# A change to a kernel

A Trainium2 kernel in Tile for eight cores. Each change is traced through the code before it is run; then its result is given, and at the end why.

## The inputs

From the reference program:

~~~python
kernel_name = 'mk_seq_preln_d2_jaxref_r8_7f50ee'
~~~

The reference program's inputs, by name, type and shape, before any split over the cores:

~~~text
L0_attn_x: bfloat16 [2, 512, 256]
L0_attn_Wq: bfloat16 [256, 256]
L0_attn_bq: bfloat16 [256]
L0_attn_Wk: bfloat16 [256, 256]
L0_attn_bk: bfloat16 [256]
L0_attn_Wv: bfloat16 [256, 256]
L0_attn_bv: bfloat16 [256]
L0_attn_Wo: bfloat16 [256, 256]
L0_attn_bo: bfloat16 [256]
L0_ffn_gate_w: bfloat16 [8, 256]
L0_ffn_w_gate: bfloat16 [8, 256, 176]
L0_ffn_w_up: bfloat16 [8, 256, 176]
L0_ffn_w_down: bfloat16 [8, 176, 256]
L0_ffn_sw_gate: bfloat16 [256, 704]
L0_ffn_sw_up: bfloat16 [256, 704]
L0_ffn_sw_down: bfloat16 [704, 256]
L0_ffn_shared_gate_w: bfloat16 [256, 1]
L1_attn_Wqkv: bfloat16 [256, 768]
L1_attn_bqkv: bfloat16 [768]
L1_attn_Wout: bfloat16 [256, 256]
L1_attn_bout: bfloat16 [256]
L1_attn_slopes: bfloat16 [16]
L1_ffn_router_w: bfloat16 [256, 8]
L1_ffn_gate_w: bfloat16 [8, 256, 512]
L1_ffn_up_w: bfloat16 [8, 256, 512]
L1_ffn_down_w: bfloat16 [8, 512, 256]
~~~

## The kernel

This version passes the check below.

~~~python
import concourse.bass as bass
import concourse.tile as tile
from concourse import mybir
F32 = mybir.dt.float32
F16 = mybir.dt.float16
BF = mybir.dt.bfloat16
I32 = mybir.dt.int32
U32 = mybir.dt.uint32
ACT = mybir.ActivationFunctionType
OP = mybir.AluOpType
X = mybir.AxisListType.X
GROUPS = [list(range(8))]
EPS = 1e-5
LO, HI = 1e-18, 1e30
def input_shard_spec():
    return {"L0_attn_x": ("core_a", None, None)}
def kernel(tc, ins, outs):
    nc = tc.nc
    with (
        tc.sbuf_pool(name="sb", bufs=1) as sb,
        tc.sbuf_pool(name="wk", bufs=3) as wk,
        tc.psum_pool(name="ps", bufs=2) as ps,
        nc.allow_low_precision("fp16 activations"),
        nc.allow_non_contiguous_dma("small strided loads"),
    ):
        body = Body(tc, nc, sb, wk, ps, ins, outs)
        with tc.manual_schedule():
            body.run()
class Body:
    def __init__(self, tc, nc, sb, wk, ps, ins, outs):
        self.tc, self.nc, self.sb, self.wk, self.ps, self.ins, self.outs = tc, nc, sb, wk, ps, ins, outs
        self.n = 0
    def t(self, shape, dt, name):
        return self.sb.tile(shape, dt, name=name, tag=name)
    def w(self, shape, dt, tag, bufs=None):
        self.n += 1
        return self.wk.tile(shape, dt, name=f"{tag}_{self.n}", tag=tag, bufs=bufs)
    def bank(self, shape=(128, 4, 128), dt=F32):
        self.n += 1
        return self.ps.tile(list(shape), dt, name=f"bk_{self.n}", tag="bk", bufs=4)
    def one(self, shape=(128, 512), dt=F32):
        self.n += 1
        return self.ps.tile(list(shape), dt, name=f"one_{self.n}", tag="one", bufs=2)
    def misc(self, shape=(128, 512), dt=F32):
        self.n += 1
        return self.ps.tile(list(shape), dt, name=f"misc_{self.n}", tag="misc", bufs=2)
    def memz(self, eng, t, shape_f32):
        eng.memset(t, 0.0)
    def warm(self, n, cols=512):
        if not n:
            return
        p = self.misc()
        for _ in range(n):
            self.nc.tensor.matmul(p[:, 0:cols], lhsT=self.junk[:, 0:128], rhs=self.junk[:, 0:cols], start=True, stop=True)
    def ln_stat(self):
        nc = self.nc
        st = self.w([128, 6], F32, "bnst", 2)
        nc.vector.bn_stats(out=st[:], in_=self.acc[:])
        mv = self.w([128, 2], F32, "bnmv", 2)
        nc.vector.bn_aggr(out=mv[:], in_=st[:])
        ve = self.w([128, 1], F32, "bnve", 2)
        nc.vector.tensor_scalar_add(ve[:], mv[:, 1:2], EPS)
        rs = self.w([128, 1], F32, "bnrs", 2)
        nc.gpsimd.tensor_tensor(out=rs[:], in0=ve[:], in1=self.mhalf[:, 0:1], op=OP.pow)
        return mv, rs
    def ln_T(self, name, mv, rs, want_lo=True):
        nc = self.nc
        xn = self.t([128, 256], F32, "xn" + name)
        nc.vector.tensor_scalar(out=xn[:], in0=self.acc[:], scalar1=mv[:, 0:1], scalar2=rs[:], op0=OP.subtract, op1=OP.mult)
        pt = self.misc([128, 2, 128], F32)
        for k in range(2):
            nc.tensor.transpose(pt[:, k, :], xn[:, k * 128:(k + 1) * 128], self.id32[:])
        hT = self.t([128, 2, 128], F16, "hT" + name)
        nc.scalar.activation(out=hT[:], in_=pt[:], func=ACT.Copy)
        if not want_lo:
            return hT, None
        lT = self.t([128, 2, 128], F16, "lT" + name)
        nc.vector.tensor_tensor(out=lT[:], in0=pt[:], in1=hT[:], op=OP.subtract)
        return hT, lT
    def router(self, n, hT, lT, wr):
        pr = self.misc([128, n])
        for i, x in enumerate((hT, lT)):
            for k in range(2):
                self.nc.tensor.matmul(pr[:], lhsT=x[:, k, :], rhs=wr[:, k, :], start=(i + k == 0), stop=(i + k == 2))
        return pr
    def run(self):
        nc, tc, ins, t = self.nc, self.tc, self.ins, self.t
        x = ins["L0_attn_x"]
        xt = t([128, 4, 256], BF, "xt")
        for i in range(2):
            (nc.sync, nc.scalar)[i].dma_start(
                out=xt[:, 2 * i:2 * i + 2, :], in_=x[0, i * 256:(i + 1) * 256, :].rearrange("(t p) c -> p t c", p=128)
            )
        wnat = {}
        def load_nat(eng, k):
            wnat[k] = t([128, 2, 256], BF, "nat" + k)
            eng.dma_start(out=wnat[k][:], in_=ins["L0_attn_" + k].rearrange("(o p) c -> p o c", p=128))
        load_nat(nc.sync, "Wk")
        load_nat(nc.scalar, "Wq")
        load_nat(nc.sync, "Wv")
        brow = t([4, 128], BF, "brow")
        for i, k in enumerate(("bq", "bk")):
            nc.sync.dma_start(out=brow[2 * i:2 * i + 2, :], in_=ins["L0_attn_" + k].rearrange("(g p) -> g p", p=128))
        brow1 = t([8, 4, 32], BF, "brow1")
        nc.vector.memset(brow1[:], 0.0)
        self.junk = t([128, 512], F16, "junk")
        nc.vector.memset(self.junk[:].bitcast(F32), 0.0)
        def load_brow(eng, tl, r, nm, off):
            eng.dma_start(
                out=tl[4 * r:4 * r + 4, :, 0:16], in_=ins[nm][off:off + 256].rearrange("(g j d) -> g j d", g=4, j=4)
            )
        pid = nc.sync.partition_id()
        own_sp = pid & 3
        scr = t([128, 1], F32, "scr")
        nc.vector.memset(scr[:], 0.0)
        nc.scalar.activation(out=scr[:], in_=scr[:], func=ACT.Exp)
        id32 = self.id32 = t([128, 128], F32, "id32")
        nc.gpsimd.memset(id32[:], 1.0)
        one1 = t([128, 1], F32, "one1")
        nc.gpsimd.memset(one1[:], 1.0)
        self.mhalf = t([128, 4], F32, "mhalf")
        nc.gpsimd.memset(self.mhalf[:], -0.5)
        nc.gpsimd.affine_select(out=id32[:], in_=id32[:], pattern=[[1, 128]], compare_op=OP.is_equal, fill=0.0, base=0, channel_multiplier=-1)
        wT = {}
        idb = t([128, 128], BF, "idb")
        idh = self.idh = t([128, 128], F16, "idh")
        nc.vector.tensor_copy(out=idb[:], in_=id32[:])
        nc.vector.tensor_copy(out=idh[:], in_=id32[:])
        mask = t([128, 8], F32, "mask")
        nc.gpsimd.memset(mask[:], 1.0)
        nc.gpsimd.affine_select(out=mask[:], in_=mask[:], pattern=[[-16, 8]], compare_op=OP.is_ge, fill=0.0, base=0, channel_multiplier=1)
        nc.gpsimd.affine_select(out=mask[:], in_=mask[:], pattern=[[16, 8]], compare_op=OP.is_ge, fill=0.0, base=15, channel_multiplier=-1)
        blk = t([128, 4], F32, "blk")
        nc.gpsimd.tensor_tensor(out=blk[:], in0=mask[:, 0:8:2], in1=mask[:, 1:8:2], op=OP.add)
        vaug = t([128, 4, 16, 17], F16, "vaug")
        nc.gpsimd.memset(vaug[:, :, :, 16:17], 1.0)
        xh = t([128, 4, 256], F16, "xh")
        xT = t([128, 2, 512], F16, "xT")
        bst = t([128, 4, 6], F32, "bst")
        bmv = t([128, 4, 2], F32, "bmv")
        brs = t([128, 4], F32, "brs")
        bve = t([128, 4], F32, "bve")
        def stat(i):
            nc.vector.bn_stats(out=bst[:, i, :], in_=xt[:, i, :])
        def aggr(i):
            nc.vector.bn_aggr(out=bmv[:, i, :], in_=bst[:, i, :])
        def rstd(a):
            nc.vector.tensor_scalar_add(bve[:, a:a + 2], bmv[:, a:a + 2, 1], EPS)
            nc.gpsimd.tensor_tensor(out=brs[:, a:a + 2], in0=bve[:, a:a + 2], in1=self.mhalf[:, 0:2], op=OP.pow)
        def norm(i):
            nc.vector.tensor_scalar(
                out=xh[:, i, :], in0=xt[:, i, :], scalar1=bmv[:, i, 0:1], scalar2=brs[:, i:i + 1], op0=OP.subtract, op1=OP.mult
            )
        self.warm(8)
        own_pe = nc.tensor.partition_id() & 3
        def wtrans(k):
            pt = self.one([128, 2, 2, 128], BF)
            for o in range(2):
                for c in range(2):
                    nc.tensor.transpose(pt[:, c, o, :], wnat[k][:, o, c * 128:(c + 1) * 128], idb[:])
            return pt
        stat(0), stat(1), aggr(0), aggr(1), rstd(0)
        stat(2), stat(3), aggr(2), aggr(3), rstd(2)
        for k in ("Wk", "Wq"):
            pt = wtrans(k)
            wT[k] = t([128, 2, 256], BF, "T" + k)
            nc.scalar.activation(out=wT[k][:], in_=pt[:].rearrange("p c o q -> p c (o q)"), func=ACT.Copy, scale=0.25 if k == "Wq" else 1.0)
        norm(0), norm(1)
        pxt = [self.misc([128, 2, 256], F16) for _ in range(2)]
        def xtr(i):
            for k in range(2):
                nc.tensor.transpose(pxt[i // 2][:, k, i % 2 * 128:i % 2 * 128 + 128], xh[:, i, k * 128:(k + 1) * 128], idh[:])
        xtr(0), xtr(1)
        nc.scalar.activation(out=xT[:, :, 0:256], in_=pxt[0][:], func=ACT.Copy)
        ptv = wtrans("Wv")
        bpt = self.one([128, 4], BF)
        nc.tensor.transpose(bpt[:], brow[:], idb[0:4, 0:4])
        norm(2), norm(3)
        bkc = t([128, 2], F32, "bkc")
        nc.vector.tensor_copy(out=bkc[:], in_=bpt[:, 2:4])
        bqc = t([128, 2], F32, "bqc")
        nc.vector.tensor_scalar_mul(bqc[:], bpt[:, 0:2], 0.25)
        xtr(2), xtr(3)
        nc.vector.tensor_copy(out=xT[:, :, 256:512], in_=pxt[1][:])
        WvT = t([128, 2, 256], BF, "WvT")
        nc.scalar.activation(out=WvT[:], in_=ptv[:].rearrange("p c o q -> p c (o q)"), func=ACT.Copy)
        xo = t([128, 256], BF, "xo")
        nc.sync.dma_start(out=xo[:], in_=x[0, bass.ds(own_sp * 128, 128), :])
        load_nat(nc.sync, "Wo")
        grow = t([16, 256], BF, "grow")
        nc.gpsimd.memset(grow[:], 0.0)
        def row(nm, off, n):
            r = t([128, n], BF, "row" + nm + str(off))
            nc.sync.dma_start(out=r[:], in_=ins[nm][off:off + n].partition_broadcast(128))
            return r
        slb = row("L1_attn_slopes", 0, 16)
        sg0 = t([128, 2, 768], BF, "sg0")
        su0 = t([128, 2, 768], BF, "su0")
        for wt, nm in ((sg0, "L0_ffn_sw_gate"), (su0, "L0_ffn_sw_up")):
            nc.gpsimd.memset(wt[:, :, 704:], 0.0)
            nc.sync.dma_start(out=wt[:, :, 0:704], in_=ins[nm].rearrange("(k p) i -> p k i", p=128))
        sd0 = t([128, 6, 256], BF, "sd0")
        nc.gpsimd.memset(sd0[64:128, 5, :], 0.0)
        nc.sync.dma_start(out=sd0[:, 0:5, :], in_=ins["L0_ffn_sw_down"][0:640, :].rearrange("(c p) h -> p c h", p=128))
        nc.sync.dma_start(out=sd0[0:64, 5, :], in_=ins["L0_ffn_sw_down"][640:704, :])
        bor = row("L0_attn_bo", 0, 256)
        nc.sync.dma_start(out=grow[0:8, :], in_=ins["L0_ffn_gate_w"][:, :])
        nc.sync.dma_start(out=grow[8:9, :], in_=ins["L0_ffn_shared_gate_w"].rearrange("c o -> o c"))
        nc.sync.dma_start(out=grow[9:10, :], in_=ins["L0_attn_bv"][0:256].unsqueeze(0))
        for r in range(2):
            load_brow(nc.sync, brow1, r, "L1_attn_bqkv", 256 * r)
        wg0 = t([128, 2, 8, 176], BF, "wg0")
        wu0 = t([128, 2, 8, 176], BF, "wu0")
        for wt, nm in ((wg0, "L0_ffn_w_gate"), (wu0, "L0_ffn_w_up")):
            for k in range(2):
                nc.sync.dma_start(out=wt[:, k], in_=ins[nm][:, k * 128:(k + 1) * 128, :].rearrange("e p i -> p e i"))
        wdm = t([128, 8, 256], BF, "wdm")
        nc.sync.dma_start(out=wdm[:], in_=ins["L0_ffn_w_down"][:, 0:128, :].rearrange("e p h -> p e h"))
        wdr = t([128, 4, 256], BF, "wdr")
        nc.gpsimd.memset(wdr[:].rearrange("p a h -> p (a h)").bitcast(F32), 0.0)
        dsrc = ins["L0_ffn_w_down"][:, 128:176, :].rearrange("(q o) p h -> o p q h", o=2)
        nc.sync.dma_start(out=wdr[0:48], in_=dsrc[0])
        nc.sync.dma_start(out=wdr[64:112], in_=dsrc[1])
        wqkv = t([128, 2, 768], BF, "wqkv")
        nc.sync.dma_start(out=wqkv[:], in_=ins["L1_attn_Wqkv"].rearrange("(k p) i -> p k i", p=128))
        wout = t([128, 4, 256], BF, "wout")
        nc.gpsimd.memset(wout[:].rearrange("p g c -> p (g c)").bitcast(F32), 0.0)
        for j in range(4):
            nc.sync.dma_start(out=wout[32 * j:32 * j + 16], in_=ins["L1_attn_Wout"].rearrange("(g j d) c -> j d g c", g=4, j=4)[j])
        r1b = t([128, 2, 8], BF, "r1b")
        nc.sync.dma_start(out=r1b[:], in_=ins["L1_ffn_router_w"].rearrange("(k p) e -> p k e", p=128))
        boutr = row("L1_attn_bout", 0, 256)
        brkv = t([1, 512], BF, "brkv")
        nc.sync.dma_start(out=brkv[:], in_=ins["L1_attn_bqkv"][256:768].unsqueeze(0))
        wg1 = t([128, 8, 2, 512], BF, "wg1")
        wu1 = t([128, 8, 2, 512], BF, "wu1")
        wd1 = t([128, 8, 4, 256], BF, "wd1")
        for e in range(8):
            nc.sync.dma_start(out=wg1[:, e], in_=ins["L1_ffn_gate_w"][e].rearrange("(k p) i -> p k i", p=128))
            nc.sync.dma_start(out=wu1[:, e], in_=ins["L1_ffn_up_w"][e].rearrange("(k p) i -> p k i", p=128))
            nc.sync.dma_start(out=wd1[:, e], in_=ins["L1_ffn_down_w"][e].rearrange("(c p) h -> p c h", p=128))
        KT = t([128, 2, 512], F16, "KT")
        qz = t([128, 2, 8, 128], F16, "qz")
        pqs = {}
        def kproj(g):
            pk = self.bank([128, 512])
            for c in range(2):
                nc.tensor.matmul(pk[:], lhsT=wT["Wk"][:, c, g * 128:(g + 1) * 128], rhs=xT[:, c, :], start=(c == 0), stop=(c == 1))
            return pk
        def qproj(g):
            pqs[g] = self.misc([128, 1, 128])
            for c in range(2):
                nc.tensor.matmul(
                    pqs[g][:, 0, :], lhsT=wT["Wq"][:, c, g * 128:(g + 1) * 128], rhs=xT[:, c, bass.ds(own_pe * 128, 128)],
                    start=(c == 0), stop=(c == 1),
                )
        def zq(u, a=0, b=4):
            g, o = u // 2, u % 2 * 4
            nc.vector.scalar_tensor_tensor(
                out=qz[:, g, o + a:o + b, :], in0=pqs[g][:].to_broadcast([128, b - a, 128]), scalar=bqc[:, g:g + 1],
                in1=mask[:, o + a:o + b].unsqueeze(2).to_broadcast([128, b - a, 128]), op0=OP.add, op1=OP.mult,
            )
        def vproj(a):
            pv = self.one([128, 2, 256])
            for i in (a, a + 1):
                for c in range(2):
                    nc.tensor.matmul(pv[:, i - a, :], lhsT=xT[:, c, i * 128:(i + 1) * 128], rhs=WvT[:, c, :], start=(c == 0), stop=(c == 1))
            nc.vector.tensor_copy(out=vaug[:, a:a + 2, :, 0:16], in_=pv[:].rearrange("p t (h d) -> p t h d", h=16))
        pTs = {}
        def ST(u, kc):
            st = self.bank()
            g, o = u // 2, u % 2 * 4
            nc.tensor.matmul(
                st[:].rearrange("p j i -> p (j i)"), lhsT=KT[:, g, kc * 128:(kc + 1) * 128],
                rhs=qz[:, g, o:o + 4, :].rearrange("p j i -> p (j i)"), start=True, stop=True,
            )
            pTs[u, kc] = self.w([128, 4, 128], BF, "pT", 6)
            nc.scalar.activation(out=pTs[u, kc][:], in_=st[:], func=ACT.Exp)
        def PV(u, kc):
            for j in range(4):
                h = 4 * u + j
                nc.tensor.matmul(
                    po[:, h, :], lhsT=pTs[u, kc][:, j, :], rhs=vaug[:, kc, h, :],
                    start=(u == 0 and kc == 0 and j == 0), stop=(kc == 3), skip_group_check=True,
                )
        rec = t([128, 16], F32, "rec")
        ctxh = t([128, 16, 16], F16, "ctxh")
        def ctx(a, b):
            nc.vector.reciprocal(out=rec[:, a:b], in_=po[:, a:b, 16])
            nc.vector.tensor_tensor(
                out=ctxh[:, a:b, :], in0=po[:, a:b, 0:16], in1=rec[:, a:b].unsqueeze(2).to_broadcast([128, b - a, 16]), op=OP.mult
            )
        pk = kproj(0)
        nc.scalar.activation(out=KT[:, 0, :], in_=pk[:], func=ACT.Identity, bias=bkc[:, 0:1])
        qproj(0)
        zq(0)
        qproj(1)
        zq(1)
        ST(0, 0), ST(0, 1)
        vproj(0)
        ST(0, 2)
        pk = kproj(1)
        nc.vector.tensor_scalar(out=KT[:, 1, :], in0=pk[:], scalar1=bkc[:, 1:2], scalar2=None, op0=OP.add)
        ST(0, 3)
        vproj(2)
        zq(2)
        po = self.misc([128, 16, 17])
        ST(1, 0), PV(0, 0), ST(1, 1), PV(0, 1), ST(1, 2), PV(0, 2), ST(1, 3), PV(0, 3)
        zq(3)
        iot = t([128, 8], F32, "iot")
        nc.gpsimd.iota(iot[:], pattern=[[1, 8]], base=0, channel_multiplier=0, allow_small_or_imprecise_dtypes=True)
        slf = t([128, 16], F32, "slf")
        nc.gpsimd.tensor_copy(out=slf[:], in_=slb[:])
        dif = t([128, 128], F32, "dif")
        nc.gpsimd.iota(dif[:], pattern=[[1, 128]], base=0, channel_multiplier=-1, allow_small_or_imprecise_dtypes=True)
        nc.gpsimd.tensor_scalar(out=dif[:], in0=dif[:], scalar1=0.0, scalar2=-1.0, op0=OP.max, op1=OP.mult)
        darg = t([128, 16, 128], F32, "darg")
        dmat = darg
        for q in range(4):
            nc.gpsimd.tensor_tensor(
                out=darg[:, 4 * q:4 * q + 4], in0=dif[:].unsqueeze(1).to_broadcast([128, 4, 128]),
                in1=slf[:, 4 * q:4 * q + 4].unsqueeze(2).to_broadcast([128, 4, 128]), op=OP.mult,
            )
        pos = t([128, 2], F32, "pos")
        nc.gpsimd.iota(pos[:, 0:1], pattern=[[0, 1]], base=-128, channel_multiplier=1, allow_small_or_imprecise_dtypes=True)
        ineg = t([128, 128], F32, "ineg")
        nc.gpsimd.iota(ineg[:], pattern=[[-1, 128]], base=0, channel_multiplier=0, allow_small_or_imprecise_dtypes=True)
        kdec = t([128, 16], F32, "kdec")
        nc.gpsimd.tensor_tensor(out=kdec[:], in0=slf[:], in1=pos[:, 0:1].to_broadcast([128, 16]), op=OP.mult)
        age = t([128, 4, 3], F32, "age")
        nc.gpsimd.iota(age[:], pattern=[[128, 4], [-128, 3]], base=-128, channel_multiplier=0, allow_small_or_imprecise_dtypes=True)
        val = t([128, 4, 3], F32, "val")
        nc.gpsimd.tensor_scalar(out=val[:], in0=age[:], scalar1=0.0, scalar2=None, op0=OP.is_ge)
        nc.gpsimd.tensor_scalar(out=age[:], in0=age[:], scalar1=0.0, scalar2=-1.0, op0=OP.max, op1=OP.mult)
        slm = t([128, 4, 4], F32, "slm")
        nc.gpsimd.tensor_tensor(out=slm[:], in0=slf[:].rearrange("p (g j) -> p g j", g=4), in1=blk[:].unsqueeze(1).to_broadcast([128, 4, 4]), op=OP.mult)
        sl2 = t([128, 4, 2], F32, "sl2")
        nc.gpsimd.tensor_tensor(out=sl2[:], in0=slm[:, :, 0:2], in1=slm[:, :, 2:4], op=OP.add)
        slp = t([128, 4], F32, "slp")
        nc.gpsimd.tensor_tensor(out=slp[:], in0=sl2[:, :, 0], in1=sl2[:, :, 1], op=OP.add)
        coef = t([128, 12, 4], F32, "coef")
        nc.gpsimd.tensor_tensor(
            out=coef[:], in0=age[:].rearrange("p a b -> p (a b)").unsqueeze(2).to_broadcast([128, 12, 4]),
            in1=slp[:].unsqueeze(1).to_broadcast([128, 12, 4]), op=OP.mult,
        )
        dqa = t([128, 4, 128], F32, "dqa")
        nc.gpsimd.tensor_tensor(
            out=dqa[:], in0=ineg[:].unsqueeze(1).to_broadcast([128, 4, 128]),
            in1=slp[:].unsqueeze(2).to_broadcast([128, 4, 128]), op=OP.mult,
        )
        dq = dqa
        xb = t([128, 256], F32, "xb")
        nc.gpsimd.tensor_tensor(out=xb[:], in0=xo[:], in1=bor[:], op=OP.add)
        selc = t([128, 8], F16, "selc")
        nc.gpsimd.tensor_tensor(out=selc[:], in0=idh[:, 0:8], in1=idh[:, 32:40], op=OP.add)
        selm = t([128, 8, 64], F16, "selm")
        nc.gpsimd.tensor_copy(out=selm[:], in_=selc[:].unsqueeze(2).to_broadcast([128, 8, 64]))
        cat = t([128, 128], F16, "cat")
        nc.gpsimd.memset(cat[:].bitcast(F32), 0.0)
        def dexp(q):
            nc.scalar.activation(out=dmat[:, 4 * q:4 * q + 4], in_=darg[:, 4 * q:4 * q + 4], func=ACT.Exp)
        ST(2, 0), PV(1, 0), ST(2, 1), PV(1, 1), ST(2, 2), PV(1, 2), ST(2, 3), PV(1, 3)
        ctx(0, 8)
        ptw = self.one([128, 2, 2, 128], BF)
        for o in range(2):
            for c in range(2):
                nc.tensor.transpose(ptw[:, c, o, :], wnat["Wo"][:, o, c * 128:(c + 1) * 128], idb[:])
        WoT = t([128, 2, 256], BF, "WoT")
        nc.vector.tensor_copy(out=WoT[:], in_=ptw[:].rearrange("p c o q -> p c (o q)"))
        pg = self.one([128, 3, 16], BF)
        for k in range(2):
            nc.tensor.transpose(pg[:, k, :], grow[:, k * 128:(k + 1) * 128], idb[0:16, 0:16])
        nc.tensor.transpose(pg[:, 2, 0:8], brow1[:].rearrange("r j d -> r (j d)"), idb[0:8, 0:8])
        bvT = t([128, 2], F16, "bvT")
        nc.vector.tensor_copy(out=bvT[:], in_=pg[:, 0:2, 9])
        wr0 = t([128, 2, 16], BF, "wr0")
        nc.vector.tensor_copy(out=wr0[:], in_=pg[:, 0:2, :])
        bpad1 = t([128, 8], F32, "bpad1")
        nc.vector.tensor_copy(out=bpad1[:], in_=pg[:, 2, 0:8])
        px = self.one([128, 256])
        cT = t([128, 2, 128], F16, "cT")
        cf = ctxh[:].rearrange("p h d -> p (h d)")
        def octxT(k):
            pc = self.misc([128, 128], F16)
            nc.tensor.transpose(pc[:], cf[:, k * 128:(k + 1) * 128], idh[:])
            nc.vector.tensor_copy(out=cT[:, k, :], in_=pc[:])
        def oproj(k):
            nc.tensor.matmul(px[:], lhsT=cT[:, k, :], rhs=WoT[:, k, :], start=False, stop=(k == 1))
        def obias():
            for k in range(2):
                nc.tensor.matmul(px[:], lhsT=bvT[:, k:k + 1].to_broadcast([128, 128]), rhs=WoT[:, k, :], start=(k == 0), stop=False)
        acc = self.acc = t([128, 256], F32, "acc")
        ST(3, 0), PV(2, 0), ST(3, 1), PV(2, 1)
        octxT(0)
        ST(3, 2), PV(2, 2), ST(3, 3), PV(2, 3)
        obias(), oproj(0)
        ctx(8, 12)
        PV(3, 0), PV(3, 1), PV(3, 2), PV(3, 3)
        ctx(12, 16)
        octxT(1)
        oproj(1)
        fin = t([128, 16], F32, "fin")
        nc.vector.tensor_scalar(out=fin[:], in0=po[:, :, 16], scalar1=LO, scalar2=None, op0=OP.is_ge)
        fin2 = t([128, 16], F32, "fin2")
        nc.vector.scalar_tensor_tensor(out=fin2[:], in0=po[:, :, 16], scalar=HI, in1=fin[:], op0=OP.is_le, op1=OP.mult)
        fin3 = t([128, 1], F32, "fin3")
        nc.vector.tensor_reduce(out=fin3[:], in_=fin2[:], axis=X, op=OP.add)
        nc.vector.tensor_tensor(out=acc[:], in0=px[:], in1=xb[:], op=OP.add)
        pf = self.misc([1, 1])
        nc.tensor.matmul(pf[:], lhsT=fin3[:], rhs=one1[:], start=True, stop=True)
        flag = t([1, 1], I32, "flag")
        nc.vector.tensor_scalar(out=flag[:], in0=pf[:], scalar1=2047.5, scalar2=None, op0=OP.is_lt)
        def attention_max():
            nonlocal po, px
            po = self.misc([128, 16, 17])
            mx = t([128, 16], F32, "mx")
            for h in range(16):
                g, j = h // 8, h % 8
                st = self.bank([128, 512])
                nc.tensor.matmul(st[:], lhsT=qz[:, g, j, :], rhs=KT[:, g, :], start=True, stop=True)
                nc.vector.tensor_reduce(out=mx[:, h:h + 1], in_=st[:], axis=X, op=OP.max, negate=True)
                P = self.w([128, 4, 128], BF, "pT", 6)
                nc.scalar.activation(out=P[:].rearrange("p k i -> p (k i)"), in_=st[:], func=ACT.Exp, bias=mx[:, h:h + 1])
                pp = self.one([128, 4, 128], BF)
                for kc in range(4):
                    nc.tensor.transpose(pp[:, kc, :], P[:, kc, :], idb[:])
                PT = self.w([128, 4, 128], BF, "pT", 6)
                nc.vector.tensor_copy(out=PT[:], in_=pp[:])
                for kc in range(4):
                    nc.tensor.matmul(po[:, h, :], lhsT=PT[:, kc, :], rhs=vaug[:, kc, h, :], start=(kc == 0), stop=(kc == 3))
            ctx(0, 16)
            px = self.one([128, 256])
            obias()
            for k in range(2):
                octxT(k), oproj(k)
            nc.vector.tensor_tensor(out=acc[:], in0=px[:], in1=xb[:], op=OP.add)
            nc.scalar.activation(out=scr[:], in_=scr[:], func=ACT.Silu)
        for q in range(4):
            dexp(q)
        nc.scalar.activation(out=kdec[:], in_=kdec[:], func=ACT.Exp)
        nc.scalar.activation(out=coef[:], in_=coef[:], func=ACT.Exp)
        nc.scalar.activation(out=dq[:], in_=dqa[:], func=ACT.Exp)
        nc.scalar.activation(out=scr[:], in_=scr[:], func=ACT.Silu)
        mv, rs = self.ln_stat()
        self.warm(5)
        with tc.If(nc.values_load(flag[:], min_val=0, max_val=1) != 0):
            attention_max()
            mv2, rs2 = self.ln_stat()
            nc.vector.tensor_copy(out=mv[:], in_=mv2[:])
            nc.vector.tensor_copy(out=rs[:], in_=rs2[:])
        hT, lT = self.ln_T("0", mv, rs)
        wm = []
        for nm, wt in (("wgm", wg0), ("wum", wu0)):
            m = t([128, 2, 8, 64], BF, nm)
            nc.gpsimd.memset(m[:, :, :, 48:64], 0.0)
            for k in range(2):
                nc.gpsimd.tensor_copy(out=m[:, k, :, 0:48], in_=wt[:, k, :, 128:176])
            wm.append(m)
        def gu(u):
            pu = []
            for q in range(2):
                pu.append(self.bank([128, 3, 128]))
                for c in range(3):
                    for k in range(2):
                        if u < 4:
                            w = (wg0, wu0)[q][:, k, 2 * u + c, 0:128] if c < 2 else wm[q][:, k, 2 * u:2 * u + 2, :].rearrange("p o m -> p (o m)")
                        else:
                            o = (u - 4) * 384 + c * 128
                            w = (sg0, su0)[q][:, k, o:o + 128]
                        nc.tensor.matmul(pu[q][:, c, :], lhsT=w, rhs=hT[:, k, :], start=(k == 0), stop=(k == 1))
                if q == 0:
                    sl = self.w([128, 3, 128], F32, "sl0")
                    nc.scalar.activation(out=sl[:], in_=pu[0][:], func=ACT.Silu)
            return pu[1], sl
        def hid(pu, sl, cw=None):
            if cw is not None:
                sc = self.w([128, 3, 128], F32, "sc0")
                nc.vector.tensor_tensor(out=sc[:], in0=cw[:], in1=sl[:], op=OP.mult)
                sl = sc
            h = self.w([128, 3, 128], F16, "h0")
            nc.vector.tensor_tensor(out=h[:], in0=pu[:], in1=sl[:], op=OP.mult)
            return h
        def cweights(u):
            pc = self.misc([128, 3, 128])
            for c in range(3):
                nc.tensor.matmul(pc[:, c, :], lhsT=selc[:, 2 * u + c:2 * u + c + 1].to_broadcast([128, 128]) if c < 2 else selm[:, 2 * u:2 * u + 2, :].rearrange("p o m -> p (o m)"), rhs=catT[:], start=True, stop=True)
            return pc
        pd = self.one([128, 256])
        psd = self.one([128, 256])
        def down(u, h):
            for c in range(3):
                if u < 4:
                    w = wdm[:, 2 * u + c, :] if c < 2 else wdr[:, u, :]
                    nc.tensor.matmul(pd[:], lhsT=h[:, c, :], rhs=w, start=(u + c == 0), stop=(u == 3 and c == 2))
                else:
                    nc.tensor.matmul(psd[:], lhsT=h[:, c, :], rhs=sd0[:, 3 * (u - 4) + c, :], start=(u == 4 and c == 0), stop=(u == 5 and c == 2))
        g4 = gu(4)
        pr = self.router(16, hT, lT, wr0)
        g5 = gu(5)
        lg = t([128, 16], F32, "lg0")
        nc.vector.tensor_copy(out=lg[:], in_=pr[:])
        top = t([128, 8], F32, "top0")
        nc.vector.max(out=top[:], in_=lg[:, 0:8])
        tix = t([128, 8], U32, "tix0")
        nc.vector.max_index(tix[:], top[:], lg[:, 0:8])
        dsg = t([128, 2], F32, "dsg")
        nc.vector.tensor_tensor(out=dsg[:, 0:1], in0=top[:, 0:1], in1=top[:, 1:2], op=OP.subtract)
        nc.vector.tensor_copy(out=dsg[:, 1:2], in_=lg[:, 8:9])
        sgt = t([128, 2], F32, "sgt")
        nc.scalar.activation(out=sgt[:], in_=dsg[:], func=ACT.Tanh, scale=0.5)
        tif = t([128, 8], F32, "tif0")
        nc.vector.tensor_copy(out=tif[:], in_=tix[:])
        h4 = hid(*g4)
        sg = t([128, 2], F32, "sg")
        nc.vector.tensor_scalar(out=sg[:], in0=sgt[:], scalar1=0.5, scalar2=0.5, op0=OP.mult, op1=OP.add)
        w2 = t([128, 1], F32, "w2")
        nc.vector.tensor_scalar(out=w2[:], in0=sgt[:, 0:1], scalar1=-0.5, scalar2=0.5, op0=OP.mult, op1=OP.add)
        nc.vector.tensor_scalar(out=cat[:, 0:8], in0=iot[:], scalar1=tif[:, 0:1], scalar2=sg[:, 0:1], op0=OP.is_equal, op1=OP.mult)
        nc.vector.tensor_scalar(out=cat[:, 32:40], in0=iot[:], scalar1=tif[:, 1:2], scalar2=w2[:], op0=OP.is_equal, op1=OP.mult)
        g0 = gu(0)
        down(4, h4)
        h5 = hid(*g5)
        pct = self.misc([128, 128], F16)
        nc.tensor.transpose(pct[:], cat[:], idh[:])
        catT = t([128, 128], F16, "catT")
        nc.vector.tensor_copy(out=catT[:], in_=pct[:])
        cw0 = cweights(0)
        g1 = gu(1)
        cw1 = cweights(1)
        down(5, h5)
        h0 = hid(*g0, cw0)
        g2 = gu(2)
        down(0, h0)
        cw2 = cweights(2)
        h1 = hid(*g1, cw1)
        nc.vector.scalar_tensor_tensor(out=acc[:], in0=psd[:], scalar=sg[:, 1:2], in1=acc[:], op0=OP.mult, op1=OP.add)
        g3 = gu(3)
        cw3 = cweights(3)
        down(1, h1)
        h2 = hid(*g2, cw2)
        down(2, h2)
        self.warm(2)
        h3 = hid(*g3, cw3)
        down(3, h3)
        nc.vector.tensor_tensor(out=acc[:], in0=pd[:], in1=acc[:], op=OP.add)
        nc.gpsimd.affine_select(out=dmat[:], in_=dmat[:], pattern=[[0, 16], [1, 128]], compare_op=OP.is_ge, fill=0.0, base=0, channel_multiplier=-1)
        w1pad = t([128, 2, 8, 4, 32], BF, "w1pad")
        nc.gpsimd.memset(w1pad[:].rearrange("p k g j d -> p (k g j d)").bitcast(F32), 0.0)
        for k in range(2):
            nc.gpsimd.tensor_copy(out=w1pad[:, k, :, :, 0:16], in_=wqkv[:, k, 0:512].rearrange("p (g j d) -> p g j d", g=8, j=4))
        kd = t([128, 16, 32], F16, "kd")
        nc.gpsimd.memset(kd[:].rearrange("p h d -> p (h d)").bitcast(F32), 0.0)
        v1 = t([128, 16, 32], F16, "v1")
        nc.gpsimd.memset(v1[:].rearrange("p h d -> p (h d)").bitcast(F32), 0.0)
        Sb = t([128, 4, 32], F16, "Sb")
        nc.gpsimd.memset(Sb[:].rearrange("p g e -> p (g e)").bitcast(F32), 0.0)
        ones = t([1, 128], F16, "ones")
        nc.gpsimd.memset(ones[:], 1.0)
        pid = nc.gpsimd.partition_id()
        own_pl = pid & 3
        grp = (pid & 4) * 64
        nc.gpsimd.tensor_tensor(
            out=coef[:], in0=coef[:], in1=val[:].rearrange("p a b -> p (a b)").unsqueeze(2).to_broadcast([128, 12, 4]), op=OP.mult,
        )
        pk = self.one([128, 256])
        pv = self.one([128, 256])
        for i, p in enumerate((pk, pv)):
            nc.tensor.matmul(p[:], lhsT=ones[:], rhs=brkv[:, 256 * i:256 * i + 256], start=True, stop=False)
        mv, rs = self.ln_stat()
        self.warm(5)
        hT, _ = self.ln_T("1", mv, rs, want_lo=False)
        accb = t([128, 256], F32, "accb")
        nc.gpsimd.tensor_tensor(out=accb[:], in0=acc[:], in1=boutr[:], op=OP.add)
        for i, p in enumerate((pk, pv)):
            for k in range(2):
                nc.tensor.matmul(p[:], lhsT=hT[:, k, :], rhs=wqkv[:, k, 256 + 256 * i:512 + 256 * i], start=False, stop=(k == 1))
        nc.vector.tensor_tensor(
            out=kd[:, :, 0:16], in0=pk[:].rearrange("p (h d) -> p h d", h=16), in1=kdec[:].unsqueeze(2).to_broadcast([128, 16, 16]), op=OP.mult,
        )
        nc.scalar.activation(out=v1[:, :, 0:16], in_=pv[:].rearrange("p (h d) -> p h d", h=16), func=ACT.Copy)
        def qkT(o):
            pp = []
            for a, b in ((0, 3), (3, 4)):
                p = self.bank([128, b - a, 128])
                for g in range(a, b):
                    for k in range(2):
                        nc.tensor.matmul(p[:, g - a, :], lhsT=w1pad[:, k, o + g].rearrange("p j d -> p (j d)"), rhs=hT[:, k, :], start=(k == 0), stop=(k == 1))
                pp.append(p)
            return pp
        def bias1(dst, pp, o):
            nc.vector.tensor_tensor(out=dst[:, 0:3], in0=pp[0][:], in1=bpad1[:, o:o + 3].unsqueeze(2).to_broadcast([128, 3, 128]), op=OP.add)
            nc.scalar.activation(out=dst[:, 3, :], in_=pp[1][:, 0, :], func=ACT.Identity, bias=bpad1[:, o + 3:o + 4])
        q1 = t([128, 4, 128], F16, "q1")
        k1 = t([128, 4, 128], F16, "k1")
        bias1(q1, qkT(0), 0)
        bias1(k1, qkT(4), 4)
        pU = self.misc([128, 4, 16])
        for g in range(4):
            for j in range(4):
                h = 4 * g + j
                nc.tensor.matmul(pU[32 * j:32 * j + 32, g, :], lhsT=kd[:, h, :], rhs=v1[:, h, 0:16], start=True, stop=True)
        U = t([128, 64], F32, "U")
        nc.vector.tensor_copy(out=U[:], in_=pU[:].rearrange("p g e -> p (g e)"))
        Ua = t([128, 8, 64], F32, "Ua")
        with tc.collective(replica_groups=GROUPS, shared_outs=[Ua[:]], sems=1) as cc:
            (recv,) = cc.sems
            inc = cc.remote_dma_broadcast_einops(Ua[:], U[:], remote_sem=recv, repeat="R p f -> S p R f")
            qd = t([128, 4, 128], F16, "qd")
            nc.gpsimd.tensor_tensor(out=qd[:], in0=q1[:], in1=dq[:], op=OP.mult)
            sd = [t([128, 4, 128], F16, f"sd{j}") for j in range(4)]
            dv = dmat[:].rearrange("p (g j) i -> p j g i", g=4)
            pss = [self.bank() for _ in range(4)]
            for g in range(4):
                for j in range(4):
                    nc.tensor.matmul(pss[j][:, g, :], lhsT=k1[32 * j:32 * j + 32, g, :], rhs=q1[32 * j:32 * j + 32, g, :], start=True, stop=True)
            for j in range(4):
                nc.vector.tensor_tensor(out=sd[j][:], in0=pss[j][:], in1=dv[:, j], op=OP.mult)
            po1 = [self.one([128, 2, 128]), self.misc([128, 2, 128])]
            for p in po1:
                nc.tensor.matmul(p[:].rearrange("p g i -> p (g i)"), lhsT=self.junk[:, 0:128], rhs=self.junk[:, 0:256], start=True, stop=False, skip_group_check=True)
            def intra(j):
                for g in range(4):
                    nc.tensor.matmul(
                        po1[g // 2][32 * j:32 * j + 32, g % 2, :], lhsT=v1[:, 4 * g + j, :], rhs=sd[j][:, g, :],
                        start=False, stop=(j == 3), skip_group_check=True,
                    )
            intra(0), intra(1)
            cc.wait_inc(recv, inc, acquire=[Ua[:]])
        St = t([128, 3, 4, 16], F32, "St")
        nc.gpsimd.tensor_tensor(
            out=St[:], in0=Ua[:].rearrange("p r f -> p (r f)")[:, bass.ds(grp, 192)].rearrange("p (r g e) -> p r g e", r=3, g=4),
            in1=coef[:, bass.ds(own_pl * 3, 3), :].unsqueeze(3).to_broadcast([128, 3, 4, 16]), op=OP.mult,
        )
        nc.gpsimd.tensor_tensor(out=St[:, 0], in0=St[:, 0], in1=St[:, 1], op=OP.add)
        nc.gpsimd.tensor_tensor(out=Sb[:, :, 0:16], in0=St[:, 0], in1=St[:, 2], op=OP.add)
        intra(2)
        for g in range(4):
            for j in range(4):
                sl = slice(32 * j, 32 * j + 32)
                nc.tensor.matmul(po1[g // 2][sl, g % 2, :], lhsT=Sb[sl, g, :], rhs=qd[sl, g, :], start=False, stop=False, skip_group_check=True)
        intra(3)
        oT = t([128, 4, 128], F16, "oT")
        nc.scalar.activation(out=oT[:, 0:2], in_=po1[0][:], func=ACT.Copy)
        nc.vector.tensor_copy(out=oT[:, 2:4], in_=po1[1][:])
        px = self.one([128, 256])
        for g in range(4):
            nc.tensor.matmul(px[:], lhsT=oT[:, g, :], rhs=wout[:, g, :], start=(g == 0), stop=(g == 3))
        nc.vector.tensor_tensor(out=acc[:], in0=px[:], in1=accb[:], op=OP.add)
        mv, rs = self.ln_stat()
        self.warm(5)
        hT, lT = self.ln_T("2", mv, rs)
        def gu1(e, halves=1):
            n = 4 // halves
            h = self.w([128, 4, 128], BF, "h1")
            for a in range(halves):
                pu = []
                for q, wt in enumerate((wg1, wu1)):
                    pu.append(self.bank())
                    for c in range(n):
                        o = (a * n + c) * 128
                        for k in range(2):
                            nc.tensor.matmul(pu[q][:, c, :], lhsT=wt[:, e, k, o:o + 128], rhs=hT[:, k, :], start=(k == 0), stop=(k == 1))
                    if q == 0:
                        sl = self.w([128, 4, 128], F32, "sl1", 2)
                        nc.scalar.activation(out=sl[:, 0:n], in_=pu[0][:, 0:n], func=ACT.Silu)
                nc.vector.tensor_tensor(out=h[:, a * n:a * n + n], in0=pu[1][:, 0:n], in1=sl[:, 0:n], op=OP.mult)
            return h
        yb = t([128, 256], BF, "yb")
        def down1(e, h):
            pd = self.one([128, 256])
            for c in range(4):
                nc.tensor.matmul(pd[:], lhsT=h[:, c, :], rhs=wd1[:, e, c, :], start=(c == 0), stop=(c == 3))
            nc.vector.scalar_tensor_tensor(
                out=(yb if e == 7 else acc)[:], in0=pd[:], scalar=cm[:, e:e + 1], in1=acc[:], op0=OP.mult, op1=OP.add,
            )
        h = gu1(0)
        pr = self.router(8, hT, lT, r1b)
        lg = t([128, 8], F32, "lg1")
        nc.vector.tensor_scalar_min(lg[:], pr[:], 17.5)
        top = t([128, 8], F32, "top1")
        nc.vector.max(out=top[:], in_=lg[:])
        tix = t([128, 8], U32, "tix1")
        nc.vector.max_index(tix[:], top[:], lg[:])
        mp = t([128, 1], F32, "mp")
        nc.scalar.activation(out=mp[:], in_=top[:, 0:1], func=ACT.Tanh, scale=0.5)
        tif = t([128, 1], F32, "tif1")
        nc.vector.tensor_copy(out=tif[:], in_=tix[:, 0:1])
        nc.vector.tensor_scalar(out=mp[:], in0=mp[:], scalar1=0.5, scalar2=0.5, op0=OP.mult, op1=OP.add)
        cm = t([128, 8], F32, "cm")
        nc.vector.tensor_scalar(out=cm[:], in0=iot[:], scalar1=tif[:], scalar2=mp[:], op0=OP.is_equal, op1=OP.mult)
        for e in range(1, 8):
            hn = gu1(e, 2 if e == 7 else 1)
            down1(e - 1, h)
            h = hn
        down1(7, h)
        ya = t([128, 8, 256], BF, "ya")
        with tc.collective(replica_groups=GROUPS, shared_outs=[ya[:]], sems=1) as cc:
            (recv,) = cc.sems
            inc = cc.remote_dma_broadcast_einops(ya[:], yb[:], remote_sem=recv, repeat="R p f -> S p R f")
            cc.wait_inc(recv, inc, acquire=[ya[:]])
        nc.sync.dma_start(out=self.outs[0][:, :, :].rearrange("b (c p) f -> p (b c) f", p=128), in_=ya[:])
~~~

## The check

Each version is built for the chip and then run in the instruction-level simulator with its race detector on. The run must end, and the outputs must be finite and agree with the reference within bounds. A version can fail by a data race, a semaphore race, a deadlock, NaN or inf, wrong values, a read of memory that it has not written, or a refusal by the build. The simulator fills memory that was never written with NaN and refuses most reads of bytes that still belong to an earlier tile. Tile gives a tile its slot at its first write; tiles of one tag take their slots in the order in which the code first writes them, while other ready work may be reordered; a deadlock over slots is found when the kernel is built.

## Change 1, to the kernel above

~~~diff
--- before.py
+++ after.py
@@ -4,6 +4,7 @@
 F32 = mybir.dt.float32
 F16 = mybir.dt.float16
 BF = mybir.dt.bfloat16
+F32R = mybir.dt.float32r
 I32 = mybir.dt.int32
 U32 = mybir.dt.uint32
 ACT = mybir.ActivationFunctionType
@@ -11,7 +12,7 @@
 X = mybir.AxisListType.X
 GROUPS = [list(range(8))]
 EPS = 1e-5
-LO, HI = 1e-18, 1e30
+SHIFT, LO, HI = 30.0, 1e-26, 1e30
 def input_shard_spec():
     return {"L0_attn_x": ("core_a", None, None)}
 def kernel(tc, ins, outs):
@@ -116,6 +117,8 @@
         nc.scalar.activation(out=scr[:], in_=scr[:], func=ACT.Exp)
         id32 = self.id32 = t([128, 128], F32, "id32")
         nc.gpsimd.memset(id32[:], 1.0)
+        shift = t([128, 1], F32, "shift")
+        nc.gpsimd.memset(shift[:], -SHIFT)
         one1 = t([128, 1], F32, "one1")
         nc.gpsimd.memset(one1[:], 1.0)
         self.mhalf = t([128, 4], F32, "mhalf")
@@ -132,8 +135,8 @@
         nc.gpsimd.affine_select(out=mask[:], in_=mask[:], pattern=[[16, 8]], compare_op=OP.is_ge, fill=0.0, base=15, channel_multiplier=-1)
         blk = t([128, 4], F32, "blk")
         nc.gpsimd.tensor_tensor(out=blk[:], in0=mask[:, 0:8:2], in1=mask[:, 1:8:2], op=OP.add)
-        vaug = t([128, 4, 16, 17], F16, "vaug")
-        nc.gpsimd.memset(vaug[:, :, :, 16:17], 1.0)
+        vaug = t([128, 4, 16, 17], F32R, "vaug")
+        nc.gpsimd.tensor_copy(out=vaug[:, :, :, 16:17], in_=id32[:, 0:1].unsqueeze(1).unsqueeze(1).to_broadcast([128, 4, 16, 1]))
         xh = t([128, 4, 256], F16, "xh")
         xT = t([128, 2, 512], F16, "xT")
         bst = t([128, 4, 6], F32, "bst")
@@ -274,8 +277,8 @@
                 st[:].rearrange("p j i -> p (j i)"), lhsT=KT[:, g, kc * 128:(kc + 1) * 128],
                 rhs=qz[:, g, o:o + 4, :].rearrange("p j i -> p (j i)"), start=True, stop=True,
             )
-            pTs[u, kc] = self.w([128, 4, 128], BF, "pT", 6)
-            nc.scalar.activation(out=pTs[u, kc][:], in_=st[:], func=ACT.Exp)
+            pTs[u, kc] = self.w([128, 4, 128], F32R, "pT", 5)
+            nc.scalar.activation(out=pTs[u, kc][:], in_=st[:], func=ACT.Exp, bias=shift[:])
         def PV(u, kc):
             for j in range(4):
                 h = 4 * u + j
@@ -419,12 +422,12 @@
                 st = self.bank([128, 512])
                 nc.tensor.matmul(st[:], lhsT=qz[:, g, j, :], rhs=KT[:, g, :], start=True, stop=True)
                 nc.vector.tensor_reduce(out=mx[:, h:h + 1], in_=st[:], axis=X, op=OP.max, negate=True)
-                P = self.w([128, 4, 128], BF, "pT", 6)
+                P = self.w([128, 4, 128], BF, "pTb", 2)
                 nc.scalar.activation(out=P[:].rearrange("p k i -> p (k i)"), in_=st[:], func=ACT.Exp, bias=mx[:, h:h + 1])
                 pp = self.one([128, 4, 128], BF)
                 for kc in range(4):
                     nc.tensor.transpose(pp[:, kc, :], P[:, kc, :], idb[:])
-                PT = self.w([128, 4, 128], BF, "pT", 6)
+                PT = self.w([128, 4, 128], F32R, "pT", 5)
                 nc.vector.tensor_copy(out=PT[:], in_=pp[:])
                 for kc in range(4):
                     nc.tensor.matmul(po[:, h, :], lhsT=PT[:, kc, :], rhs=vaug[:, kc, h, :], start=(kc == 0), stop=(kc == 3))
~~~

### Trace

1. Hunks in order.
 - `F32R` is added as a dtype name.
 - `LO` goes from 1e-18 to 1e-26, and `SHIFT = 30.0` is new.
 - A `shift` tile [128, 1] F32 is memset to -30 by GpSimd, between the memset of `id32` and that of `one1`.
 - `vaug` goes from F16 to F32R. Its column 16 was a memset of 1.0 and is now a GpSimd `tensor_copy` from `id32[:, 0:1]`, broadcast to [128, 4, 16, 1].
 - `pTs` goes from BF with 6 buffers to F32R with 5, and its Exp gets `bias=shift[:]`.
 - In `attention_max`, `P` moves to tag "pTb" (BF, 2 buffers). `PT` keeps tag "pT" and becomes F32R with 5 buffers.

2. `shift`: its only writer is `nc.gpsimd.memset(shift[:], -SHIFT)`, early in `run`. Its readers are the Exps in `ST`, all later in program order, so Tile orders the read after the write. The Trainium skill's ScalarE page lists a [128, 1] per-partition bias as an operand applied before the function, so the Exp yields exp(s - 30). The operand is legal and written.

3. Does the shift break the range test? Denominators scale by e^-30, about 9.4e-14. For logits near 0 over 512 keys a row sum is about 4.8e-11, between `LO` = 1e-26 and `HI` = 1e30. The ratio in `ctx` cancels the factor. F32R is a 4-byte format, and a value near 1e-13 is normal in fp32, whereas F16 would have lost it. The shift alone is harmless.

4. Slots of "pT", now 5, run by hand.
 - `ST(0,0)` to `ST(0,3)` take 4, and `ST(1,0)` takes the fifth.
 - `ST(1,1)` is the sixth and needs the slot of (0,0). `PV(0,0)`, its last reader, is written before `ST(1,1)`, so the PE reaches that reader first and nothing circular forms.
 - Middle trip: `ST(2,0), PV(1,0), ST(2,1)`. The live set before `ST(2,0)` is (1,0) to (1,3), four tiles; it becomes five, `PV(1,0)` frees one, and `ST(2,1)` takes it.
 - Last trip: at `ST(3,3)` the live set is (2,3) and (3,0) to (3,3), five, as `PV(2,2)` is written before it.
 - Five slots suffice.

5. Fallback slots: "pTb" has 2 slots, and each head's `P` is read by four transposes that precede the next head's `P`. `PT` takes one "pT" slot per head, read by four matmuls before the next head's write. Old `pTs` tiles all have their readers written before the `If`. No cycle.

6. Space: `vaug` is 4·16·17 = 1088 elements, so 2176 to 4352 bytes. "pT" goes from 6·1024 = 6144 to 5·2048 = 10240, and "pTb" adds 2048. With `shift` that is a growth of about 8.3 KiB. The largest tiles (`wg1`, `wu1`, `wd1` 49152; the layer 0 and projection weights about 32 KB) and the rest come to roughly 165 KiB against 208 usable. Room remains, well outside 5 KiB of the limit.

7. F32R legality. In `PV`, `lhsT=pTs[u, kc][:, j, :]` and `rhs=vaug[:, kc, h, :]` are both F32R. In the fallback, `PT` and `vaug` are both F32R too. The writers of these tiles are a ScalarE activation, a VectorE `tensor_copy` from PSUM and the GpSimd `tensor_copy`, each with an F32R output. The GpSimd source is SBUF, as its lack of a PSUM port demands. The moving width is 17 columns and the output is fp32 in PSUM. The Trainium skill does not say whether an odd float32r width is refused; no printed line decides it. The transposes of `P` in the fallback stay BF in and out with `idb`.

8. PSUM: `po` is still [128, 16, 17] fp32, 272·4 = 1088 bytes, one bank. `start` remains only on u = 0, kc = 0, j = 0; later heads find clear bits in their own columns and overwrite. The fallback keeps `start=(kc == 0)` per head, each head finishing its own group first. Unaltered by the dtype.

9. The new read of `id32[:, 0:1]`: which content does it see? GpSimd writes `id32` twice, in this order:
 - `nc.gpsimd.memset(id32[:], 1.0)`;
 - `nc.gpsimd.affine_select(out=id32[:], ... pattern=[[1, 128]], compare_op=OP.is_equal, fill=0.0, base=0, channel_multiplier=-1)`.
 
 The select keeps an element where i - p equals 0 and writes 0.0 elsewhere, giving the identity matrix that `idb`, `idh` and `ln_T` use. The copy into `vaug` comes after `blk`, hence after the select. Its RAW dependency is on the select's write, so the ones of the memset are already gone.

10. Column 0 of the identity is 1 on partition 0 and 0 on partitions 1 to 127. The broadcast runs along the free dimension only, so `vaug[0, kc, h, 16]` = 1 and `vaug[p, kc, h, 16]` = 0 for every other p. Does anything rewrite column 16? `vproj` writes `vaug[:, a:a + 2, :, 0:16]`, columns 0 to 15 only. Nothing restores it.

11. Consequence in `PV`: the contraction runs over 128 key tokens per chunk. Column 16 of `po` sums only keys 0, 128, 256 and 384 instead of all 512. Columns 0 to 15 still sum all keys. `ctx` multiplies by the reciprocal of that short sum, so with near-even weights the context is about 512/4 = 128 times too large.

12. Does the flag notice or repair it? Four terms near e^-30 give about 3.7e-13, above 1e-26, so `fin` is 1 and the branch is not taken. Were it taken, `attention_max` uses the same `vaug` and divides by the same short sum. The value is positive, so the reciprocal stays finite. The wrong context goes through `oproj` into `acc`, the residual stream, and from there to the output.

13. Weighing: ordering, slots and space close. The copy from `id32` is certain on every schedule and gives finite, badly scaled attention. The remaining doubt is a build refusal of the 17-column float32r matmul, which would come earlier but which no printed line supports. The forecast is finite values that miss the reference.

Verdict before the run: it gives wrong values (chance of passing: 3 in 100).

### Result

The version produced NaN or inf.

~~~text
concourse.bass_interp.WorkerFailure: Worker process crashed during simulation: 1 (exit code 1), 2 (exit code 1), 3 (exit code 1), 4 (exit code 1), 5 (exit code 1), 6 (exit code 1), 7 (exit code 1), 8 (exit code 1)
Worker 1 raised bass_rust.NonfiniteError: misc_46_491 has 2915 nonfinite elements, 17.791748046875%
(The other workers' errors are in this exception's `raised`, and on stderr.)
~~~

## Trying a fix

Steps 9 to 11 found it: column 16 of `vaug` comes from the identity. Counting `self.n`, `misc_46` is `pc` of `octxT(0)`, with 16384 elements. Its 2915 nonfinite ones are likely F16 overflow in `ctxh`, where uneven weights make the four-key sum tiny. All partitions need 1.0.

~~~diff
--- before.py
+++ after.py
@@ -137,5 +137,5 @@
         nc.gpsimd.tensor_tensor(out=blk[:], in0=mask[:, 0:8:2], in1=mask[:, 1:8:2], op=OP.add)
         vaug = t([128, 4, 16, 17], F32R, "vaug")
-        nc.gpsimd.tensor_copy(out=vaug[:, :, :, 16:17], in_=id32[:, 0:1].unsqueeze(1).unsqueeze(1).to_broadcast([128, 4, 16, 1]))
+        nc.gpsimd.tensor_copy(out=vaug[:, :, :, 16:17], in_=one1[:, 0:1].unsqueeze(1).unsqueeze(1).to_broadcast([128, 4, 16, 1]))
         xh = t([128, 4, 256], F16, "xh")
         xT = t([128, 2, 512], F16, "xT")
~~~

`one1` is filled with 1.0 on all 128 partitions before the copy and never rewritten, so column 16 sums all 512 keys and `ctx` gives weighted means again. Shape, dtype, engine and space stay as they were. The run already got past the build and the first 17-column float32r matmuls. What remains is a later fault hidden by the first, such as a sum outside `LO` to `HI` or the untried fallback, which looks unlikely. Chance of passing: 91 in 100.

The patched version was refused by the build.

~~~text
(Matmult: I-351)Source Kernel "test_kernel:timed_kernel"File "kernel.py",line 285 [INTERNAL_ERROR] [NCC_IXCG864] ISA check failed - Please open a support ticket at https:/issues/new. You may also be able to obtain more information using the 'XLA_IR_DEBUG' and 'XLA_HLO_DEBUG' environment variables.
~~~

### A second try, on top of the first

The first fault is gone and a hidden one shows: no nonfinite values are reported, and the build now refuses a matmul, `NCC_IXCG864`, at line 285. Counted from the hunk header at 277, that line is the `nc.tensor.matmul` in `PV`. Before the change it ran with BF and F16 operands; now both are F32R, with `vaug[:, kc, h, :]` and `po[:, h, :]` 17 columns wide. The message names no rule, so the odd width, or the 68-byte head step that starts odd heads off an 8-byte boundary, is the likely cause. Changing `vaug` and `pTs` to F32R set it off. A repair needs even width and even steps in both tensors: 18 columns, the spare one written. The fallback matmul shares them and is mended too.

~~~diff
--- before.py
+++ after.py
@@ -136,6 +136,6 @@
         blk = t([128, 4], F32, "blk")
         nc.gpsimd.tensor_tensor(out=blk[:], in0=mask[:, 0:8:2], in1=mask[:, 1:8:2], op=OP.add)
-        vaug = t([128, 4, 16, 17], F32R, "vaug")
-        nc.gpsimd.tensor_copy(out=vaug[:, :, :, 16:17], in_=one1[:, 0:1].unsqueeze(1).unsqueeze(1).to_broadcast([128, 4, 16, 1]))
+        vaug = t([128, 4, 16, 18], F32R, "vaug")
+        nc.gpsimd.tensor_copy(out=vaug[:, :, :, 16:18], in_=one1[:, 0:1].unsqueeze(1).unsqueeze(1).to_broadcast([128, 4, 16, 2]))
         xh = t([128, 4, 256], F16, "xh")
         xT = t([128, 2, 512], F16, "xT")
@@ -308,5 +308,5 @@
         vproj(2)
         zq(2)
-        po = self.misc([128, 16, 17])
+        po = self.misc([128, 16, 18])
         ST(1, 0), PV(0, 0), ST(1, 1), PV(0, 1), ST(1, 2), PV(0, 2), ST(1, 3), PV(0, 3)
         zq(3)
@@ -416,5 +416,5 @@
         def attention_max():
             nonlocal po, px
-            po = self.misc([128, 16, 17])
+            po = self.misc([128, 16, 18])
             mx = t([128, 16], F32, "mx")
             for h in range(16):
~~~

Every F32R matmul now moves 18 columns, and its head offsets are multiples of 72 bytes. `po` takes 16·18·4 = 1152 bytes, still within one 2048-byte bank, and `vaug` grows by 256 bytes per partition. Column 17 of `vaug` duplicates the ones, column 17 of `po` is never read, and columns 0 to 16 keep their meaning. The main risk is that the ISA check objects to something other than evenness, which the message leaves open. Chance of passing: 90 in 100.

The patched version passed the check.

The pass confirms that both faults are cured with the shift and F32R kept; the patched version was not run on a chip. It gives up one spare column. Even width and 8-byte head steps changed together, so the run does not say which one the ISA check wanted; the second try's "needs even width and even steps" is not shown. The output does not say whether the run took the fallback branch. The first try's "already got past the build" was false: the next run was refused there, at a matmul that the first try had left as it was.

## Why change 1 failed

The first rule comes from the code: the denominator column must hold 1 for every key. Before the change, the memset of 1.0 filled it on all partitions. The message names `misc_46`, not `rec`, and 2915 = 16·182 + 3 is no multiple of the 16 columns of a token and head, so infinite reciprocals do not explain it. Per-element values were not run.

The second rule comes from the runs. The F32R matmul into `po` was refused with 17 columns and accepted with 18, where the head step is a multiple of 8 bytes as well. BF and F16 operands had kept the 17-column form legal.

On a chip the same program order would give the same short denominator, so attention would be wrong there too, whether F16 overflows or not, if the build let the 17-column form through; this was not run.

The trace in hindsight. Steps 9 to 11 found the first cause. Step 11 then assumed "near-even weights" and took one ratio, 128, for every query; step 12 concluded that "the reciprocal stays finite", and step 13 forecast finite values. A positive sum is not enough for step 12's conclusion, since the reciprocal of a sum that is small enough overflows fp32. The size of the quotient was never set against its destination, `ctxh = t([128, 16, 16], F16, "ctxh")`. The short sum holds four exponentials and the numerator 512, so the ratio has no bound near 128. The window `LO, HI = 1e-18, 1e30` and the `attention_max` fallback show that a wide spread of logits was provided for. Whether the inputs reach it is not printed, but NaN or inf deserved weight beside wrong values.

Steps 7 and 13 raised the doubt that proved to be the second fault, the 17-column float32r matmul. Step 13 expected its refusal to "come earlier"; the simulator's error was shown first, and the refusal appeared once that was mended. A nonfinite result therefore did not show that the build had accepted the matmul.

Step 12 also asked whether the flag would notice. `octxT(0)` stands before `fin` is computed and before the `If`, so the fallback could not have prevented the reported tile. In step 6 the growth is 8320 bytes plus `shift`, about 8.1 KiB, and the total is too low: the printed tiles sum to nearly 190 KiB rather than 165. That still fits in 208, with the 256 bytes that the patched version adds. The slot counts of step 4 hold.

To carry over. When a constant fill is replaced by a copy from another tile, check what that tile holds on every partition at that point of the program. If the copied value feeds a divisor, bound the quotient against the narrowest dtype it is written to before forecasting finite values. When a matmul's operands move to float32r, check the width and the byte step of what it moves and writes, and do not take a simulator error as proof that the build accepts them.
